# Attention stage: splitting the per-tile front and tile routines so that the transposes of indices and weights run one step later, after the next tile's gathered products

A Trainium2 kernel in raw Bass, reviewed for correctness before it was run.

## The reference

~~~python
import numpy as np
import jax
import jax.numpy as jnp
def _softmax(x, axis=-1):
    return jax.nn.softmax(x, axis=axis)
def _gelu(x):
    return jax.nn.gelu(x, approximate=True)
def _silu(x):
    return jax.nn.silu(x)
def _sigmoid(x):
    return jax.nn.sigmoid(x)
def _layernorm(x, axis=-1, eps=1e-05):
    m = jnp.mean(x, axis=axis, keepdims=True)
    v = jnp.var(x, axis=axis, keepdims=True)
    return (x - m) / jnp.sqrt(v + eps)
def _scatter_add(tgt, idx, src, axis=0):
    return tgt.at[idx].add(src)
def _segment_sum(src, seg, n):
    return jax.ops.segment_sum(src, seg, n)
kernel_name = 'mk_audio_tower_d1_tok_audfeat256_r4_81ca60'
def setup_inputs(seed: int=0):
    np.random.seed(seed)
    _w = jnp.asarray
    def _rec_inputs():
        import jax
        import jax.numpy as jnp
        _rk = jax.random.key(seed)
        x = 7.22013e-05 + 1.00017 * jax.random.normal(jax.random.fold_in(_rk, 1), (16, 750, 64), jnp.float32)
        return x
    x = _rec_inputs()
    def _L0_tok_setup():
        import jax, jax.numpy as jnp
        import numpy as np
        B, T, D = (8, 1024, 64)
        N_RECUR = 2
        TW = 15
        STRIDE = 2
        key = jax.random.key(seed)
        ks = jax.random.split(key, 8)
        glorot = (2.0 / (D + D)) ** 0.5
        X = jax.random.normal(ks[0], (B, T, D), dtype=jnp.float32)
        W_in = jax.random.normal(ks[1], (N_RECUR, D, D), dtype=jnp.float32) * glorot
        b_in = jax.random.normal(ks[2], (N_RECUR, D), dtype=jnp.float32) * 0.05
        W_out = jax.random.normal(ks[3], (N_RECUR, D, D), dtype=jnp.float32) * glorot
        b_out = jax.random.normal(ks[4], (N_RECUR, D), dtype=jnp.float32) * 0.05
        core_diag = jnp.ones((D,), dtype=jnp.float32)
        conv_filter = jax.random.normal(ks[5], (TW,), dtype=jnp.float32) * (2.0 / (TW + 1)) ** 0.5
        return {'X': X, 'W_in': W_in, 'b_in': b_in, 'W_out': W_out, 'b_out': b_out, 'core_diag': core_diag, 'conv_filter': conv_filter, 'stride': STRIDE}
    _L0_tok_all = _L0_tok_setup()
    _L0_tok_in = {k: v for k, v in _L0_tok_all.items() if k in ('W_in', 'b_in', 'W_out', 'b_out', 'core_diag', 'conv_filter')}
    del _L0_tok_all
    def _L0_attn_setup():
        import jax, jax.numpy as jnp
        import numpy as np
        B, S, D = (32, 512, 64)
        LN_EPS = 1e-05
        def layer_norm(x, g, b):
            mu = jnp.mean(x, axis=-1, keepdims=True)
            var = jnp.mean(jnp.square(x - mu), axis=-1, keepdims=True)
            return (x - mu) * jax.lax.rsqrt(var + LN_EPS) * g + b
        def gru_scan(x, w_ih, w_hh, b_ih, b_hh):
            H = w_hh.shape[1]
            xp = jnp.einsum('bsd,hd->bsh', x, w_ih) + b_ih
            xp = jnp.swapaxes(xp, 0, 1)
            h0 = jnp.zeros((x.shape[0], H), x.dtype)
            def step(h, xt):
                gh = h @ w_hh.T + b_hh
                r = jax.nn.sigmoid(xt[:, :H] + gh[:, :H])
                z = jax.nn.sigmoid(xt[:, H:2 * H] + gh[:, H:2 * H])
                n = jnp.tanh(xt[:, 2 * H:] + r * gh[:, 2 * H:])
                h_new = (1.0 - z) * n + z * h
                return (h_new, h_new)
            _, ys = jax.lax.scan(step, h0, xp)
            return jnp.swapaxes(ys, 0, 1)
        key = jax.random.key(seed)
        ks = jax.random.split(key, 16)
        s = 1.0 / np.sqrt(D)
        u = lambda k, shape: jax.random.uniform(k, shape, jnp.float32, -s, s)
        return {'x': jax.random.normal(ks[0], (B, S, D), jnp.float32), 'ln_g': jnp.ones((D,), jnp.float32), 'ln_b': jnp.zeros((D,), jnp.float32), 'fwd_w_ih': u(ks[1], (3 * D, D)), 'fwd_w_hh': u(ks[2], (3 * D, D)), 'fwd_b_ih': u(ks[3], (3 * D,)), 'fwd_b_hh': u(ks[4], (3 * D,)), 'rev_w_ih': u(ks[5], (3 * D, D)), 'rev_w_hh': u(ks[6], (3 * D, D)), 'rev_b_ih': u(ks[7], (3 * D,)), 'rev_b_hh': u(ks[8], (3 * D,)), 'gate_w': u(ks[9], (D, 2 * D)), 'gate_b': u(ks[10], (D,)), 'out_w': u(ks[11], (D, D)), 'out_b': u(ks[12], (D,))}
    _L0_attn_all = _L0_attn_setup()
    _L0_attn_in = {k: v for k, v in _L0_attn_all.items() if k in ('ln_g', 'ln_b', 'fwd_w_ih', 'fwd_w_hh', 'fwd_b_ih', 'fwd_b_hh', 'rev_w_ih', 'rev_w_hh', 'rev_b_ih', 'rev_b_hh', 'gate_w', 'gate_b', 'out_w', 'out_b')}
    del _L0_attn_all
    def _L0_ffn_setup():
        import jax, jax.numpy as jnp
        import numpy as np
        DIM = 64
        HEADS = 8
        NUM_KEYS = 64
        NUM_KV = NUM_KEYS ** 2
        PK_TOPK = 16
        FINAL_TOPK = 16
        DIM_KEY = DIM // 2
        P = 2
        def _pk(x, Wq_pk, pk_keys):
            b, n, _ = x.shape
            q = (x @ Wq_pk).reshape(b, n, P, HEADS, DIM_KEY).transpose(2, 0, 1, 3, 4)
            sim = jnp.einsum('pbnhd,pkhd->pbnhk', q, pk_keys)
            scores, idx = jax.lax.top_k(sim, PK_TOPK)
            idx0 = idx[0]
            idx1 = idx[1] * NUM_KEYS
            index = (idx0[..., :, None] + idx1[..., None, :]).reshape(b, n, HEADS, PK_TOPK * PK_TOPK)
            score = (scores[0][..., :, None] + scores[1][..., None, :]).reshape(b, n, HEADS, PK_TOPK * PK_TOPK)
            final_scores, pk_idx = jax.lax.top_k(score, FINAL_TOPK)
            final_indices = jnp.take_along_axis(index, pk_idx, axis=-1)
            final_scores = jax.nn.softmax(final_scores, axis=-1)
            return (final_scores, final_indices)
        key = jax.random.key(seed)
        ks = jax.random.split(key, 7)
        b, n = (2, 256)
        std = 0.02
        x = jax.random.normal(ks[0], (b, n, DIM), dtype=jnp.float32)
        Wq_pk = jax.random.normal(ks[1], (DIM, P * HEADS * DIM_KEY), dtype=jnp.float32) * std
        pk_keys = jax.random.normal(ks[2], (P, NUM_KEYS, HEADS, DIM_KEY), dtype=jnp.float32) * std
        Wq = jax.random.normal(ks[3], (DIM, HEADS * DIM), dtype=jnp.float32) * std
        keys_table = jax.random.normal(ks[4], (NUM_KV * HEADS, DIM), dtype=jnp.float32) * std
        values_table = jax.random.normal(ks[5], (NUM_KV * HEADS, DIM), dtype=jnp.float32) * std
        Wo = jax.random.normal(ks[6], (DIM * HEADS, DIM), dtype=jnp.float32) * std
        return {'x': x, 'Wq_pk': Wq_pk, 'pk_keys': pk_keys, 'Wq': Wq, 'keys_table': keys_table, 'values_table': values_table, 'Wo': Wo}
    _L0_ffn_all = _L0_ffn_setup()
    _L0_ffn_in = {k: v for k, v in _L0_ffn_all.items() if k in ('Wq_pk', 'pk_keys', 'Wq', 'keys_table', 'values_table', 'Wo')}
    del _L0_ffn_all
    return {'x': x, 'L0_tok_W_in': _L0_tok_in['W_in'], 'L0_tok_b_in': _L0_tok_in['b_in'], 'L0_tok_W_out': _L0_tok_in['W_out'], 'L0_tok_b_out': _L0_tok_in['b_out'], 'L0_tok_core_diag': _L0_tok_in['core_diag'], 'L0_tok_conv_filter': _L0_tok_in['conv_filter'], 'L0_attn_ln_g': _L0_attn_in['ln_g'], 'L0_attn_ln_b': _L0_attn_in['ln_b'], 'L0_attn_fwd_w_ih': _L0_attn_in['fwd_w_ih'], 'L0_attn_fwd_w_hh': _L0_attn_in['fwd_w_hh'], 'L0_attn_fwd_b_ih': _L0_attn_in['fwd_b_ih'], 'L0_attn_fwd_b_hh': _L0_attn_in['fwd_b_hh'], 'L0_attn_rev_w_ih': _L0_attn_in['rev_w_ih'], 'L0_attn_rev_w_hh': _L0_attn_in['rev_w_hh'], 'L0_attn_rev_b_ih': _L0_attn_in['rev_b_ih'], 'L0_attn_rev_b_hh': _L0_attn_in['rev_b_hh'], 'L0_attn_gate_w': _L0_attn_in['gate_w'], 'L0_attn_gate_b': _L0_attn_in['gate_b'], 'L0_attn_out_w': _L0_attn_in['out_w'], 'L0_attn_out_b': _L0_attn_in['out_b'], 'L0_ffn_Wq_pk': _L0_ffn_in['Wq_pk'], 'L0_ffn_pk_keys': _L0_ffn_in['pk_keys'], 'L0_ffn_Wq': _L0_ffn_in['Wq'], 'L0_ffn_keys_table': _L0_ffn_in['keys_table'], 'L0_ffn_values_table': _L0_ffn_in['values_table'], 'L0_ffn_Wo': _L0_ffn_in['Wo']}
def reference(x, L0_tok_W_in, L0_tok_b_in, L0_tok_W_out, L0_tok_b_out, L0_tok_core_diag, L0_tok_conv_filter, L0_attn_ln_g, L0_attn_ln_b, L0_attn_fwd_w_ih, L0_attn_fwd_w_hh, L0_attn_fwd_b_ih, L0_attn_fwd_b_hh, L0_attn_rev_w_ih, L0_attn_rev_w_hh, L0_attn_rev_b_ih, L0_attn_rev_b_hh, L0_attn_gate_w, L0_attn_gate_b, L0_attn_out_w, L0_attn_out_b, L0_ffn_Wq_pk, L0_ffn_pk_keys, L0_ffn_Wq, L0_ffn_keys_table, L0_ffn_values_table, L0_ffn_Wo):
    import jax
    import jax.numpy as jnp
    def _L0_tok_ref(X, W_in, b_in, W_out, b_out, core_diag, conv_filter, stride):
        import jax, jax.numpy as jnp
        import numpy as np
        B, T, D = (8, 1024, 64)
        N_RECUR = 2
        TW = 15
        STRIDE = 2
        out = X
        for i in range(W_in.shape[0]):
            out = jnp.tanh(out @ W_in[i] + b_in[i])
        out = jnp.abs(core_diag)[None, None, :] * out * out
        n = W_out.shape[0]
        for i in range(n):
            out = jnp.tanh(out @ W_out[n - 1 - i] + b_out[n - 1 - i])
        tw = conv_filter.shape[0]
        pad = tw // 2
        out = jnp.pad(out, ((0, 0), (pad, pad), (0, 0)))
        d = out.shape[-1]
        kernel = jnp.broadcast_to(conv_filter[:, None, None], (tw, 1, d))
        out_pool = jax.lax.conv_general_dilated(out, kernel, window_strides=(stride,), padding='VALID', dimension_numbers=('NWC', 'WIO', 'NWC'), feature_group_count=d)
        return out_pool
    def _L0_attn_ref(x, ln_g, ln_b, fwd_w_ih, fwd_w_hh, fwd_b_ih, fwd_b_hh, rev_w_ih, rev_w_hh, rev_b_ih, rev_b_hh, gate_w, gate_b, out_w, out_b):
        import jax, jax.numpy as jnp
        import numpy as np
        B, S, D = (32, 512, 64)
        LN_EPS = 1e-05
        def layer_norm(x, g, b):
            mu = jnp.mean(x, axis=-1, keepdims=True)
            var = jnp.mean(jnp.square(x - mu), axis=-1, keepdims=True)
            return (x - mu) * jax.lax.rsqrt(var + LN_EPS) * g + b
        def gru_scan(x, w_ih, w_hh, b_ih, b_hh):
            H = w_hh.shape[1]
            xp = jnp.einsum('bsd,hd->bsh', x, w_ih) + b_ih
            xp = jnp.swapaxes(xp, 0, 1)
            h0 = jnp.zeros((x.shape[0], H), x.dtype)
            def step(h, xt):
                gh = h @ w_hh.T + b_hh
                r = jax.nn.sigmoid(xt[:, :H] + gh[:, :H])
                z = jax.nn.sigmoid(xt[:, H:2 * H] + gh[:, H:2 * H])
                n = jnp.tanh(xt[:, 2 * H:] + r * gh[:, 2 * H:])
                h_new = (1.0 - z) * n + z * h
                return (h_new, h_new)
            _, ys = jax.lax.scan(step, h0, xp)
            return jnp.swapaxes(ys, 0, 1)
        residual = x
        xn = layer_norm(x, ln_g, ln_b)
        fwd_out = gru_scan(xn, fwd_w_ih, fwd_w_hh, fwd_b_ih, fwd_b_hh)
        rev_out = gru_scan(xn[:, ::-1], rev_w_ih, rev_w_hh, rev_b_ih, rev_b_hh)[:, ::-1]
        g = jax.nn.sigmoid(jnp.concatenate([fwd_out, rev_out], axis=-1) @ gate_w.T + gate_b)
        combined = g * fwd_out + (1.0 - g) * rev_out
        out = combined @ out_w.T + out_b
        return out + residual
    def _L0_ffn_ref(x, Wq_pk, pk_keys, Wq, keys_table, values_table, Wo):
        import jax, jax.numpy as jnp
        import numpy as np
        DIM = 64
        HEADS = 8
        NUM_KEYS = 64
        NUM_KV = NUM_KEYS ** 2
        PK_TOPK = 16
        FINAL_TOPK = 16
        DIM_KEY = DIM // 2
        P = 2
        def _pk(x, Wq_pk, pk_keys):
            b, n, _ = x.shape
            q = (x @ Wq_pk).reshape(b, n, P, HEADS, DIM_KEY).transpose(2, 0, 1, 3, 4)
            sim = jnp.einsum('pbnhd,pkhd->pbnhk', q, pk_keys)
            scores, idx = jax.lax.top_k(sim, PK_TOPK)
            idx0 = idx[0]
            idx1 = idx[1] * NUM_KEYS
            index = (idx0[..., :, None] + idx1[..., None, :]).reshape(b, n, HEADS, PK_TOPK * PK_TOPK)
            score = (scores[0][..., :, None] + scores[1][..., None, :]).reshape(b, n, HEADS, PK_TOPK * PK_TOPK)
            final_scores, pk_idx = jax.lax.top_k(score, FINAL_TOPK)
            final_indices = jnp.take_along_axis(index, pk_idx, axis=-1)
            final_scores = jax.nn.softmax(final_scores, axis=-1)
            return (final_scores, final_indices)
        b, n, d = x.shape
        q = (x @ Wq).reshape(b, n, HEADS, DIM) * DIM ** (-0.5)
        kv_scores, indices = _pk(x, Wq_pk, pk_keys)
        offsets = jnp.arange(HEADS, dtype=indices.dtype) * NUM_KV
        ind = indices + offsets[None, None, :, None]
        k = jnp.einsum('bnhk,bnhkd->bnhd', kv_scores, keys_table[ind])
        v = jnp.einsum('bnhk,bnhkd->bnhd', kv_scores, values_table[ind])
        sim = jnp.einsum('bihd,bjhd->bhij', q, k)
        neg = -jnp.finfo(sim.dtype).max
        causal = jnp.tril(jnp.ones((n, n), dtype=bool))
        sim = jnp.where(causal, sim, neg)
        attn = jax.nn.softmax(sim, axis=-1)
        out = jnp.einsum('bhij,bjhd->bhid', attn, v)
        out = out.transpose(0, 2, 1, 3).reshape(b, n, HEADS * DIM)
        return out @ Wo
    h = _L0_tok_ref(x, L0_tok_W_in, L0_tok_b_in, L0_tok_W_out, L0_tok_b_out, L0_tok_core_diag, L0_tok_conv_filter, 2)
    h = h + _L0_attn_ref(_layernorm(h, axis=-1), L0_attn_ln_g, L0_attn_ln_b, L0_attn_fwd_w_ih, L0_attn_fwd_w_hh, L0_attn_fwd_b_ih, L0_attn_fwd_b_hh, L0_attn_rev_w_ih, L0_attn_rev_w_hh, L0_attn_rev_b_ih, L0_attn_rev_b_hh, L0_attn_gate_w, L0_attn_gate_b, L0_attn_out_w, L0_attn_out_b)
    h = h + _L0_ffn_ref(_layernorm(h, axis=-1), L0_ffn_Wq_pk, L0_ffn_pk_keys, L0_ffn_Wq, L0_ffn_keys_table, L0_ffn_values_table, L0_ffn_Wo)
    return h
_drawn_inputs = setup_inputs
def setup_inputs(seed=0):
    import zlib
    import numpy as np
    out = dict(_drawn_inputs(seed))
    spreads = {'L0_tok_core_diag': (1.0, 0.2), 'L0_attn_ln_g': (1.0, 0.6), 'L0_attn_ln_b': (0.0, 0.558)}
    factors = {'L0_attn_fwd_w_hh': 2.907,
     'L0_attn_fwd_b_ih': 5.897,
     'L0_attn_fwd_b_hh': 8.0,
     'L0_attn_rev_w_hh': 3.361,
     'L0_attn_rev_b_ih': 4.79,
     'L0_attn_rev_b_hh': 8.0,
     'L0_attn_gate_b': 8.0,
     'L0_ffn_Wq_pk': 8.0,
     'L0_ffn_pk_keys': 8.0,
     'L0_ffn_Wq': 64.0,
     'L0_ffn_keys_table': 64.0,
     'L0_ffn_values_table': 8.0,
     'L0_ffn_Wo': 8.0}
    for name, (base, spread) in spreads.items():
        noise = np.random.default_rng([zlib.crc32(name.encode()), seed]).standard_normal(out[name].shape)
        drawn = base * np.exp(spread * noise) if base else spread * noise
        out[name] = jnp.asarray(drawn.astype(out[name].dtype))
    for name, factor in factors.items():
        out[name] = (out[name] * factor).astype(out[name].dtype)
    return out
~~~

## The kernel before

This version passed the check below.

Parts that the change does not touch are left out, as marked.

~~~python
from contextlib import ExitStack
import numpy as np
import concourse.bass as bass
from concourse import mybir
ALU = mybir.AluOpType
ACT = mybir.ActivationFunctionType
AX_X = mybir.AxisListType.X
F32 = mybir.dt.float32
U32 = mybir.dt.uint32
B, T_IN, D = 16, 750, 64
TAPS, STRIDE = 15, 2
T = (T_IN - 1) // STRIDE + 1
PAD = TAPS // 2
PAIRS = B // 2
H, K, NK = 8, 16, 64
TT = 125
NT = T // TT
BLK = T_IN // TT
EPS = 1e-5
LOWEST = -3.0e38
HK = H * K
SEGMENTS = []
for _a in range(K):
    _nb = K // (_a + 1)
    if SEGMENTS and SEGMENTS[-1][2] == _nb:
        SEGMENTS[-1][1] += 1
    else:
        SEGMENTS.append([_a, 1, _nb])
CAND = sum(na * nb for _, na, nb in SEGMENTS)
GROUP = 5
NG = TT // GROUP
FIELDS = [
# ... lines 33 to 36 left out
EARLY = [
# ... lines 38 to 40 left out
WIDTH = sum(w for _, w in FIELDS)
EARLY_WIDTH = sum(w for _, w in EARLY)
V_BTOK, V_CORE, V_LNG, V_LNB, V_FILT = 0, 4, 5, 6, 7
V_BIH = V_FILT + TAPS
V_BHH = V_BIH + 3
V_GATEB = V_BHH + 3
V_OUTB = V_GATEB + 1
V_EPS = V_OUTB + 1
# ... lines 49 to 54 left out
def build(nc, x, pack, early, table, out):
    resid = nc.dram_tensor("resid", (B, D, T), F32).ap()
    with ExitStack() as ctx:
        cst = ctx.enter_context(nc.sbuf_tensor("cst", [128, WIDTH], F32))
        hist = ctx.enter_context(nc.sbuf_tensor("hist", [128, T, B], F32))
        keymat = ctx.enter_context(nc.sbuf_tensor("keymat", [64, 1024], F32))
        ps = ctx.enter_context(nc.psum_tensor("ps", [128, 8, 512], F32))
        col = fields(cst, FIELDS)
        with ExitStack() as until_gru:
            def sb(name, shape):
                return until_gru.enter_context(nc.sbuf_tensor(name, shape, F32))
# ... lines 66 to 74 left out
def token_mixer(nc, x, packs, csts, col, derived, steps, resid, ps):
    vec = col["vecs"]
    with ExitStack() as ctx:
        def sb(name, shape):
            return ctx.enter_context(nc.sbuf_tensor(name, shape, F32))
        def sem(name):
            return ctx.enter_context(nc.semaphore(name))
# ... lines 82 to 219 left out
        def _(dve):
            dve.wait_ge(s_cst, 32)
            nc.vector.tensor_tensor(derived[:, 0:3], vec[:, V_BIH:V_BIH + 3], vec[:, V_BHH:V_BHH + 3], ALU.add).then_inc(s_setup, 1)
            dve.wait_ge(s_setup, 2)
            nc.vector.tensor_scalar(derived[:, 3:4], derived[:, 1:2], -1.0, None, ALU.mult).then_inc(s_xn, 2)
            nc.vector.nop().then_inc(s_cen, 2)
            nc.vector.nop().then_inc(s_put, 2)
# ... lines 227 to 229 left out
            with dve.Fori(0, PAIRS // 2) as g:
# ... lines 231 to 241 left out
                for k in range(TAPS):
                    for u in range(2):
                        taps = padded[u][:, k:k + 2 * T - 1:STRIDE]
                        f = vec[:, V_FILT + k:V_FILT + k + 1]
                        done = s_nrm if k == TAPS - 1 else s_dve
                        if k == 0:
                            dve.wait_ge(s_th, g * 8 + (6 + u + 1))
                            nc.vector.tensor_scalar(hT[u][:, :], taps, f, None, ALU.mult).then_inc(done, 1)
                        else:
                            dve.wait_ge(s_dve, g * (2 * TAPS) + (2 * (k - 1) + u + 1))
                            nc.vector.scalar_tensor_tensor(hT[u][:, :], taps, f, hT[u][:, :],
# ... lines 253 to 280 left out
UNROLL = 22
def gru(nc, col, derived, steps, hist, ps):
    vec = col["vecs"]
    with ExitStack() as ctx:
        def sb(name, shape):
            return ctx.enter_context(nc.sbuf_tensor(name, shape, F32))
        def sem(name):
            return ctx.enter_context(nc.semaphore(name))
# ... lines 289 to 291 left out
        rn = sb("r_times_n", [128, 2, B])
        pre = sb("n_before_tanh", [128, 2, B])
        n = sb("n", [128, 2, B])
        m = sb("m", [128, 2, B])
# ... lines 296 to 303 left out
        rounds = (T - 1) // UNROLL
        assert rounds * UNROLL == T - 1 and UNROLL % 2 == 0
        def run(eng, step):
            step(0, 0, True)
            with eng.Fori(0, rounds) as i:
                for j in range(UNROLL):
                    step(i * UNROLL + (j + 1), (j + 1) % 2, False)
        @block.tensor
        def _(pe):
            def step(s, k, first):
                xs = steps[:, bass.ds(s, 1), :].rearrange("p o b -> p (o b)")
                bank = [ps[:, 4 * k + q, 0:B] for q in range(4)]
                if first:
# ... lines 317 to 319 left out
                    return
                nc.tensor.matmul(bank[0], wih[0], xs, start=True, stop=False)
                nc.tensor.matmul(bank[3], wih[2], xs, start=True, stop=True)
                nc.tensor.matmul(bank[1], wih[1], xs, start=True, stop=False)
                pe.wait_ge(s_zh, s)
                nc.tensor.matmul(bank[0], whh[0], zh[:, 1 - k, :], start=False, stop=False)
                nc.tensor.matmul(bank[2], whh[2], zh[:, 1 - k, :], start=True, stop=False)
                nc.tensor.matmul(bank[1], whh[1], zh[:, 1 - k, :], start=False, stop=False)
                pe.wait_ge(s_m, s)
                nc.tensor.matmul(bank[0], whh[0], m[:, 1 - k, :], start=False, stop=True).then_inc(s_r, 1)
                nc.tensor.matmul(bank[2], whh[2], m[:, 1 - k, :], start=False, stop=True).then_inc(s_n, 1)
                nc.tensor.matmul(bank[1], whh[1], m[:, 1 - k, :], start=False, stop=True).then_inc(s_z, 1)
            run(pe, step)
        @block.scalar
        def _(act):
            def step(s, k, first):
# ... lines 336 to 339 left out
                act.wait_ge(s_pre, s + 1)
                nc.scalar.activation(n[:, k, :], pre[:, k, :], ACT.Tanh, bias=vec[:, V_BIH + 2:V_BIH + 3]).then_inc(s_ns, 1)
            run(act, step)
        @block.vector
        def _(dve):
            def step(s, k, first):
                dve.wait_ge(s_rs, s + 1)
                dve.wait_ge(s_n, s + 1)
                if first:
                    nc.vector.tensor_scalar(rn[:, k, :], r[:, k, :], vec[:, V_BHH + 2:V_BHH + 3], None, ALU.mult).then_inc(s_rn, 1)
                else:
                    nc.vector.scalar_tensor_tensor(rn[:, k, :], ps[:, 4 * k + 2, 0:B], vec[:, V_BHH + 2:V_BHH + 3], r[:, k, :],
                                                   ALU.add, ALU.mult).then_inc(s_rn, 1)
                dve.wait_ge(s_rn, s + 1)
                nc.vector.tensor_tensor(pre[:, k, :], rn[:, k, :], ps[:, 4 * k + 3, 0:B], ALU.add).then_inc(s_pre, 1)
                dve.wait_ge(s_zs, s + 1)
                if first:
                    nc.vector.memset(zh[:, k, :], 0.0).then_inc(s_zh, 1)
                else:
                    dve.wait_ge(s_h, s)
                    nc.vector.tensor_tensor(zh[:, k, :], z[:, k, :], hist[:, bass.ds(s - 1, 1), :].rearrange("p o b -> p (o b)"),
# ... lines 361 to 367 left out
                nc.vector.tensor_tensor(hist[:, bass.ds(s, 1), :].rearrange("p o b -> p (o b)"), m[:, k, :], zh[:, k, :],
                                        ALU.add).then_inc(s_h, 1)
            run(dve, step)
def turn_and_fold(nc, col, states, hist, keymat, ps):
    with nc.semaphore("b_key_product") as s_mm, nc.semaphore("b_copied") as s_cp, nc.Block() as block:
# ... lines 373 to 386 left out
            nc.vector.tensor_copy(hist[64:128], states[64:128, ::-1, :]).then_inc(s_cp, 1)
            dve.wait_ge(s_cp, 3)
def attention(nc, cst, keymat, table, out, resid, hist, ps):
    vec = cst["vecs"]
    ident = cst["ident"]
    with ExitStack() as ctx:
        def sb(name, shape, dt=F32):
            return ctx.enter_context(nc.sbuf_tensor(name, shape, dt))
        def sem(name):
            return ctx.enter_context(nc.semaphore(name))
        rows = sb("rows", [128, TT, 2 * D])
        wmat = sb("wmat", [128, TT, H])
        wT = sb("wT", [128, NT, TT])
        idxT = sb("idxT", [128, NT, TT], U32)
        kvT = sb("kvT", [128, H, T])
        vout = sb("vout", [TT, NT, H * D])
        resb = sb("resb", [64, T])
        gate = sb("gate", [64, T])
        mix = sb("mix", [64, T])
        cen = sb("cen", [64, T])
        pre_h, pre_u = sb("pre_h", [64, T]), sb("pre_u", [64, T])
        cur_h, cur_u = sb("cur_h", [64, T]), sb("cur_u", [64, T])
        sc = sb("sc", [TT, 16, NK])
        top = sb("top", [TT, 16, K])
        topi = sb("topi", [TT, 16, K], U32)
        topf = sb("topf", [TT, 16, K])
        cs = sb("cs", [TT, H, CAND])
        ci = sb("ci", [TT, H, CAND])
        fin = sb("fin", [TT, H, K])
        posi = sb("posi", [TT, H, K], U32)
        posf = sb("posf", [TT, H, K])
        hot = sb("hot", [TT, 2, K, CAND])
        idxf = sb("idxf", [TT, H, K])
        ew = sb("ew", [TT, H, K])
        esum = sb("esum", [TT, H])
        qt = sb("qt", [64, H, TT])
        sm = sb("sm", [TT, 2, T])
        prob = sb("prob", [TT, 2, T])
        probT = sb("probT", [TT, T])
        dg = sb("dg", [TT, 2, TT])
        mx = sb("mx", [TT, 4, H])
        osb = sb("osb", [TT, D])
        s_rb = sem("c_resid_loaded")
        s_p1, s_pg, s_pt, s_po, s_ph = (sem(n) for n in ("c_gate_products", "c_gate", "c_mix", "c_out_product", "c_h"))
        s_pm, s_pc, s_pq, s_pv, s_psd, s_pu = (sem(n) for n in ("c_mean", "c_centred", "c_squared", "c_variance", "c_deviation", "c_u"))
        s_passed = sem("c_passed")
        s_chain = sem("c_pre_vector_chain")
        s_cur = sem("c_row_promoted")
        s_fs, s_fsc, s_fk = sem("c_score_product"), sem("c_scores_copied"), sem("c_scores_used")
        s_fd = sem("c_front_vector_chain")
        s_hot = sem("c_one_hot_chain")
        s_few, s_fexp = sem("c_exponents_ready"), sem("c_exponentials")
        s_fi, s_ft, s_fT = sem("c_indices_and_weights"), sem("c_turned"), sem("c_turned_copied")
        s_g = [sem(f"c_gathered{g}") for g in range(NG)]
        s_wm, s_rf, s_ke = sem("c_weight_matrix"), sem("c_row_slots_used"), sem("c_kv_copied")
        s_av, s_avc, s_aq, s_aqc = sem("c_vout_product"), sem("c_vout_copied"), sem("c_q_product"), sem("c_q_copied")
        s_s, s_sm, s_nm, s_e = sem("c_sim"), sem("c_sim_masked"), sem("c_max_negated"), sem("c_exp")
        s_ri, s_dg, s_tp, s_tpc = sem("c_sum_inverted"), sem("c_scaled_identity"), sem("c_probs_turned"), sem("c_probs_copied")
        s_o, s_osb, s_out = sem("c_out_summed"), sem("c_out_copied"), sem("c_out_stored")
        block = ctx.enter_context(nc.Block())
        def run(eng, pre, front, promote, tile):
            pre(0)
            for c in range(NT):
                front(c, 0, c)
            with eng.Fori(0, B - 1) as n:
                promote(n)
                for c in range(NT):
                    tile(n * NT + c, n, c, n * NT + (c + NT))
                    if c == 0:
                        pre(n + 1)
                    front(n * NT + (c + NT), n + 1, c)
            promote(B - 1)
            for c in range(NT):
                tile((B - 1) * NT + c, B - 1, c, B * NT)
        def settle(eng):
            eng.sem_inc(s_passed, 1)
        @block.sync
        def _(sp):
            sp.dma_start(resb[:], resid[0]).then_inc(s_rb, 16)
            def stores(n):
                for c in range(NT):
                    sp.wait_ge(s_osb, n * NT + (c + 2))
                    dst = out[bass.ds(n, 1), c * TT:(c + 1) * TT, :] if not isinstance(n, int) else out[n:n + 1, c * TT:(c + 1) * TT, :]
                    sp.dma_start(dst.rearrange("o t d -> (o t) d"), osb[:]).then_inc(s_out, 16)
            with sp.Fori(0, B - 1) as n:
                sp.wait_ge(s_ph, n + 1)
                sp.dma_start(resb[:], resid[bass.ds(n + 1, 1)].rearrange("o d t -> (o d) t")).then_inc(s_rb, 16)
                stores(n)
            stores(B - 1)
            sp.wait_ge(s_out, 16 * (B * NT + 1))
        @block.gpsimd
        def _(pool):
            with pool.Fori(0, B) as n:
                for c in range(NT):
                    pool.wait_ge(s_fT, n * NT + (c + 1))
                    for g in range(NG):
                        pool.wait_ge(s_rf, n * (NT * NG) + (c * NG + g + 1))
                        settle(pool)
                        for t in range(g * GROUP, (g + 1) * GROUP):
                            nc.gpsimd.indirect_dma_start(
                                out=rows[:, t, :], out_offset=None, in_=table[:, :],
                                in_offset=bass.IndirectOffsetOnAxis(ap=idxT[:, c, t:t + 1], axis=0),
                            ).then_inc(s_g[g], 16)
        @block.tensor
        def _(pe):
            def mm(out_, lhsT, rhs, start=True, stop=True):
                return nc.tensor.matmul(out_, lhsT, rhs, start=start, stop=stop)
            nc.tensor.nop().then_inc(s_rf, NG)
            def pre(b):
                hb = hist[:, :, bass.ds(b, 1)] if not isinstance(b, int) else hist[:, :, b:b + 1]
                hb = hb.rearrange("p t o -> p (t o)")
                mm(ps[0:64, 2, 0:T], cst["gatew"], hb)
                mm(ps[0:64, 3, 0:T], cst["diff"], hb)
                mm(ps[0:64, 4, 0:T], cst["pickrev"], hb).then_inc(s_p1, 1)
                pe.wait_ge(s_pt, b + 1)
                settle(pe)
                mm(ps[0:64, 5, 0:T], cst["outw"][0:64], mix[:]).then_inc(s_po, 1)
                pe.wait_ge(s_ph, b + 1)
                settle(pe)
                mm(ps[0:64, 2, 0:T], cst["mean"][0:64, 0:64], pre_h[:]).then_inc(s_pm, 1)
                pe.wait_ge(s_pq, b + 1)
                settle(pe)
                mm(ps[0:64, 3, 0:T], cst["mean"][0:64, 0:64], gate[:]).then_inc(s_pv, 1)
            def front(f, b, c):
                pe.wait_ge(s_pu, b + 1)
                if not (isinstance(f, int) and f == 0):
                    pe.wait_ge(s_fT, f)
                mm(ps[0:TT, 2, :], pre_u[:, c * TT:(c + 1) * TT], keymat[:, 0:512])
                mm(ps[0:TT, 3, :], pre_u[:, c * TT:(c + 1) * TT], keymat[:, 512:1024]).then_inc(s_fs, 1)
                pe.wait_ge(s_fi, f + 1)
                nc.tensor.transpose(ps[:, 2, 0:TT], idxf[:].rearrange("p h k -> p (h k)"), ident[0:TT, 0:TT])
                nc.tensor.transpose(ps[:, 2, 128:128 + TT], ew[:].rearrange("p h k -> p (h k)"),
                                    ident[0:TT, 0:TT]).then_inc(s_ft, 1)
            def promote(n):
                pass
            def tile(q, n, c, fronts):
                pe.wait_ge(s_wm, q + 1)
                pe.wait_ge(s_ke, q + 1)
                for g in range(NG):
                    pe.wait_ge(s_g[g], (q + 1) * (16 * GROUP))
                    for t in range(g * GROUP, (g + 1) * GROUP):
                        last = mm(ps[:, t // 64, (t % 64) * H:(t % 64 + 1) * H], rows[:, t, :], wmat[:, t, :])
                    last.then_inc(s_rf, 1)
                pe.wait_ge(s_ke, q + 2)
                for h in range(H):
                    last = mm(ps[0:TT, 6, h * D:(h + 1) * D], kvT[64:128, h, c * TT:(c + 1) * TT],
                              cst["wo"][64:128, h * D:(h + 1) * D])
                last.then_inc(s_av, 1)
                pe.wait_ge(s_cur, n + 1)
                pe.wait_ge(s_fT, fronts)
                settle(pe)
                for h in range(H):
                    last = mm(ps[0:64, 2 + h // 4, (h % 4) * TT:(h % 4 + 1) * TT], cst["wq"][0:64, h * D:(h + 1) * D],
                              cur_u[:, c * TT:(c + 1) * TT])
                last.then_inc(s_aq, 1)
                pe.wait_ge(s_aqc, q + 1)
                def sim(h):
                    if h >= 2:
                        pe.wait_ge(s_sm, q * H + (h - 1))
                    mm(ps[0:TT, 4 + h % 2, 0:(c + 1) * TT], qt[:, h, :], kvT[0:64, h, 0:(c + 1) * TT]).then_inc(s_s, 1)
                sim(0)
                for h in range(H):
                    if h + 1 < H:
                        sim(h + 1)
                    pe.wait_ge(s_dg, q * H + (h + 1))
                    if h == 0:
                        pe.wait_ge(s_avc, q + 1)
                    for j in range(c + 1):
                        last = mm(ps[0:TT, 6, j * TT:(j + 1) * TT], prob[:, h % 2, j * TT:(j + 1) * TT], dg[:, h % 2, :])
                    last.then_inc(s_tp, 1)
                    pe.wait_ge(s_tpc, q * H + (h + 1))
                    if h == 0:
                        pe.wait_ge(s_osb, q + 1)
                    for j in range(c + 1):
                        mm(ps[0:TT, 7, 0:D], probT[:, j * TT:(j + 1) * TT], vout[:, j, h * D:(h + 1) * D],
                           start=(h == 0 and j == 0), stop=False)
                mm(ps[0:TT, 7, 0:D], cur_h[:, c * TT:(c + 1) * TT], ident[0:64, 0:D], start=False).then_inc(s_o, 1)
            run(pe, pre, front, promote, tile)
        @block.scalar
        def _(act):
            def pre(b):
                act.wait_ge(s_p1, b + 1)
                nc.scalar.activation(gate[:], ps[0:64, 2, 0:T], ACT.Sigmoid, bias=vec[0:64, V_GATEB:V_GATEB + 1]).then_inc(s_pg, 1)
                act.wait_ge(s_pc, b + 1)
                nc.scalar.activation(gate[:], cen[:], ACT.Square).then_inc(s_pq, 1)
                act.wait_ge(s_pv, b + 1)
                nc.scalar.activation(mix[:], ps[0:64, 3, 0:T], ACT.Sqrt, bias=vec[0:64, V_EPS:V_EPS + 1]).then_inc(s_psd, 1)
            def front(f, b, c):
                act.wait_ge(s_fs, f + 1)
                if not (isinstance(f, int) and f == 0):
                    act.wait_ge(s_fk, f)
                flat = sc[:].rearrange("p g k -> p (g k)")
                nc.scalar.copy(flat[:, 0:512], ps[0:TT, 2, :])
                nc.scalar.copy(flat[:, 512:1024], ps[0:TT, 3, :]).then_inc(s_fsc, 1)
                act.wait_ge(s_few, f + 1)
                nc.scalar.activation(ew[:], ew[:], ACT.Exp).then_inc(s_fexp, 1)
            def promote(n):
                act.wait_ge(s_pu, n + 1)
                if not isinstance(n, int):
                    act.wait_ge(s_o, n * NT + 1)
                else:
                    act.wait_ge(s_o, n * NT + 1)
                nc.scalar.copy(cur_h[:], pre_h[:])
                nc.scalar.copy(cur_u[:], pre_u[:]).then_inc(s_cur, 1)
            def tile(q, n, c, fronts):
                act.wait_ge(s_rf, q * NG + 2 * NG)
                dst = kvT[:, :, c * TT:(c + 1) * TT]
                nc.scalar.copy(dst[:, :, 0:64], ps[:, 0, :].rearrange("p (t h) -> p h t", h=H))
                nc.scalar.copy(dst[:, :, 64:TT], ps[:, 1, 0:(TT - 64) * H].rearrange("p (t h) -> p h t", h=H)).then_inc(s_ke, 1)
                act.wait_ge(s_av, q + 1)
                nc.scalar.copy(vout[:, c, :], ps[0:TT, 6, :]).then_inc(s_avc, 1)
                act.wait_ge(s_aq, q + 1)
                for j in range(2):
                    last = nc.scalar.mul(qt[:, 4 * j:4 * j + 4, :], ps[0:64, 2 + j, 0:4 * TT].rearrange("p (h t) -> p h t", h=4), D ** -0.5)
                last.then_inc(s_aqc, 1)
                J = (c + 1) * TT
                for h in range(H):
                    act.wait_ge(s_nm, q * H + (h + 1))
                    if h >= 2:
                        act.wait_ge(s_tp, q * H + (h - 1))
                    nc.scalar.activation(prob[:, h % 2, 0:J], sm[:, h % 2, 0:J], ACT.Exp, bias=mx[:, 1, h:h + 1],
                                         accum_out=mx[:, 2, h:h + 1]).then_inc(s_e, 1)
                    act.wait_ge(s_tp, q * H + (h + 1))
                    nc.scalar.copy(probT[:, 0:J], ps[0:TT, 6, 0:J]).then_inc(s_tpc, 1)
                act.wait_ge(s_o, q + 2)
                act.wait_ge(s_out, q * 16 + 16)
                nc.scalar.copy(osb[:], ps[0:TT, 7, 0:D]).then_inc(s_osb, 1)
            run(act, pre, front, promote, tile)
        @block.vector
        def _(dve):
            nc.vector.nop().then_inc(s_ke, 1)
            nc.vector.nop().then_inc(s_osb, 1)
            nc.vector.nop().then_inc(s_o, 1)
            nc.vector.nop().then_inc(s_out, 16)
            def pre(b):
                dve.wait_ge(s_pg, b + 1)
                nc.vector.tensor_tensor(mix[:], gate[:], ps[0:64, 3, 0:T], ALU.mult).then_inc(s_chain, 1)
                dve.wait_ge(s_chain, b * 3 + 1)
                nc.vector.tensor_tensor(mix[:], mix[:], ps[0:64, 4, 0:T], ALU.add).then_inc(s_pt, 1)
                dve.wait_ge(s_po, b + 1)
                dve.wait_ge(s_rb, b * 16 + 16)
                if not (isinstance(b, int) and b == 0):
                    dve.wait_ge(s_cur, b)
                nc.vector.scalar_tensor_tensor(pre_h[:], ps[0:64, 5, 0:T], vec[0:64, V_OUTB:V_OUTB + 1], resb[:],
                                               ALU.add, ALU.add).then_inc(s_ph, 1)
                dve.wait_ge(s_ph, b + 1)
                dve.wait_ge(s_pm, b + 1)
                nc.vector.tensor_tensor(cen[:], pre_h[:], ps[0:64, 2, 0:T], ALU.subtract).then_inc(s_pc, 1)
                dve.wait_ge(s_psd, b + 1)
                nc.vector.reciprocal(mix[:], mix[:]).then_inc(s_chain, 1)
                dve.wait_ge(s_pc, b + 1)
                dve.wait_ge(s_chain, b * 3 + 2)
                nc.vector.tensor_tensor(pre_u[:], cen[:], mix[:], ALU.mult).then_inc(s_pu, 1)
                nc.vector.nop().then_inc(s_chain, 1)
            LINKS = 18
            def front(f, b, c):
                count = [0]
                def link(ins):
                    count[0] += 1
                    ins.then_inc(s_fd, 1)
                    dve.wait_ge(s_fd, f * LINKS + count[0])
                def top16(values, best, where, groups):
                    settle(dve)
                    for g in range(groups):
                        last = nc.vector.max(best[:, g, 0:8], values[:, g, :])
                    link(last)
                    settle(dve)
                    for g in range(groups):
                        nc.vector.max_index(where[:, g, 0:8], best[:, g, 0:8], values[:, g, :])
                    for g in range(groups):
                        last = nc.vector.match_replace(values[:, g, :], best[:, g, 0:8], values[:, g, :], LOWEST)
                    link(last)
                    settle(dve)
                    for g in range(groups):
                        last = nc.vector.max(best[:, g, 8:16], values[:, g, :])
                    link(last)
                    settle(dve)
                    for g in range(groups):
                        last = nc.vector.max_index(where[:, g, 8:16], best[:, g, 8:16], values[:, g, :])
                    return last
                dve.wait_ge(s_fsc, f + 1)
                top16(sc, top, topi, 16).then_inc(s_fk, 1)
                dve.wait_ge(s_fk, f + 1)
                link(nc.vector.tensor_copy(topf[:], topi[:]))
                nc.vector.tensor_tensor(topf[:, 0:H, :], topf[:, 0:H, :],
                                        cst["headoff"][0:TT].unsqueeze(2).broadcast_to([TT, H, K]), ALU.add)
                link(nc.vector.tensor_scalar(topf[:, H:, :], topf[:, H:, :], float(NK), None, ALU.mult))
                for src, dst in ((top, cs), (topf, ci)):
                    at = 0
                    for a, na, nb in SEGMENTS:
                        o = dst[:, :, at:at + na * nb]
                        x0, x1 = src[:, 0:H, a:a + na], src[:, H:2 * H, 0:nb]
                        if na > 1 and nb > 1:
                            o = o.rearrange("p h (a b) -> p h a b", b=nb)
                            x0 = x0.unsqueeze(3).broadcast_to([TT, H, na, nb])
                            x1 = x1.unsqueeze(2).broadcast_to([TT, H, na, nb])
                        elif nb > 1:
                            x0 = x0.broadcast_to([TT, H, nb])
                        else:
                            x1 = x1.broadcast_to([TT, H, na])
                        last = nc.vector.tensor_tensor(o, x0, x1, ALU.add)
                        at += na * nb
                link(last)
                link(top16(cs, fin, posi, H))
                nc.vector.tensor_tensor(ew[:], fin[:], fin[:, :, 0:1].broadcast_to([TT, H, K]), ALU.subtract).then_inc(s_few, 1)
                link(nc.vector.tensor_copy(posf[:], posi[:]))
                for h in range(0, H, 2):
                    nc.vector.tensor_tensor(hot[:], posf[:, h:h + 2, :].unsqueeze(3).broadcast_to([TT, 2, K, CAND]),
                                            cst["iota"][0:TT].unsqueeze(1).unsqueeze(1).broadcast_to([TT, 2, K, CAND]),
                                            ALU.is_equal).then_inc(s_hot, 1)
                    dve.wait_ge(s_hot, f * 12 + (3 * (h // 2) + 1))
                    nc.vector.tensor_tensor(hot[:], hot[:], ci[:, h:h + 2, :].unsqueeze(2).broadcast_to([TT, 2, K, CAND]),
                                            ALU.mult).then_inc(s_hot, 1)
                    dve.wait_ge(s_hot, f * 12 + (3 * (h // 2) + 2))
                    nc.vector.tensor_reduce(idxf[:, h:h + 2, :], hot[:], AX_X, ALU.add).then_inc(s_hot, 1)
                    dve.wait_ge(s_hot, f * 12 + (3 * (h // 2) + 3))
                dve.wait_ge(s_fexp, f + 1)
                link(nc.vector.tensor_reduce(esum[:], ew[:], AX_X, ALU.add))
                link(nc.vector.reciprocal(esum[:], esum[:]))
                nc.vector.tensor_tensor(ew[:], ew[:], esum[:].unsqueeze(2).broadcast_to([TT, H, K]), ALU.mult).then_inc(s_fi, 1)
                while count[0] < LINKS:
                    count[0] += 1
                    nc.vector.nop().then_inc(s_fd, 1)
                dve.wait_ge(s_ft, f + 1)
                if isinstance(b, int) is False:
                    dve.wait_ge(s_rf, f * NG - (NT - 2) * NG)
                nc.vector.tensor_copy(idxT[:, c, :], ps[:, 2, 0:TT])
                nc.vector.tensor_copy(wT[:, c, :], ps[:, 2, 128:128 + TT]).then_inc(s_fT, 1)
            def promote(n):
                pass
            def tile(q, n, c, fronts):
                dve.wait_ge(s_rf, q * NG + NG)
                dve.wait_ge(s_fT, fronts)
                nc.vector.tensor_tensor(wmat[:], wT[:, c, :].unsqueeze(2).broadcast_to([128, TT, H]),
                                        cst["mask8"].unsqueeze(1).broadcast_to([128, TT, H]), ALU.mult).then_inc(s_wm, 1)
                J = (c + 1) * TT
                mask = cst["causal"][0:TT, T - c * TT:T + TT]
                def scaled_identity(h):
                    dve.wait_ge(s_e, q * H + (h + 1))
                    nc.vector.reciprocal(mx[:, 3, h:h + 1], mx[:, 2, h:h + 1]).then_inc(s_ri, 1)
                    dve.wait_ge(s_ri, q * H + (h + 1))
                    if h >= 2:
                        dve.wait_ge(s_tp, q * H + (h - 1))
                    nc.vector.tensor_scalar(dg[:, h % 2, :], ident[0:TT, 0:TT], mx[:, 3, h:h + 1], None,
                                            ALU.mult).then_inc(s_dg, 1)
                for h in range(H):
                    dve.wait_ge(s_s, q * H + (h + 1))
                    if h >= 2:
                        dve.wait_ge(s_e, q * H + (h - 1))
                    settle(dve)
                    nc.vector.tensor_tensor_reduce(sm[:, h % 2, 0:J], ps[0:TT, 4 + h % 2, 0:J], mask, 1.0, LOWEST,
                                                   ALU.add, ALU.max, mx[:, 0, h:h + 1]).then_inc(s_sm, 1)
                    dve.wait_ge(s_sm, q * H + (h + 1))
                    nc.vector.tensor_scalar(mx[:, 1, h:h + 1], mx[:, 0, h:h + 1], -1.0, None, ALU.mult).then_inc(s_nm, 1)
                    if h >= 1:
                        scaled_identity(h - 1)
                scaled_identity(H - 1)
            run(dve, pre, front, promote, tile)
def kernel(**inputs):
    from concourse.bacc import Bacc
    from concourse.bass_utils import run_bass_kernel_spmd
    pack, early = pack_constants(inputs)
    table = np.concatenate([inputs["L0_ffn_keys_table"], inputs["L0_ffn_values_table"]], axis=1)
    arrays = {"x_dram": np.ascontiguousarray(inputs["x"]), "pack_dram": pack, "early_dram": early,
              "table_dram": np.ascontiguousarray(table)}
    nc = Bacc("TRN2", target_bir_lowering=False, num_devices=1)
    args = [nc.dram_tensor(name, a.shape, mybir.dt.from_np(a.dtype), kind="ExternalInput").ap()
            for name, a in arrays.items()]
    result = nc.dram_tensor("out_dram", (B, T, D), F32, kind="ExternalOutput").ap()
    build(nc, *args, result)
    r = run_bass_kernel_spmd(nc, [arrays], core_ids=[0])
    return r.results[0]["out_dram"]
def pack_constants(inputs):
    w = {k[3:]: np.asarray(v) for k, v in inputs.items() if k != "x"}
    def two(a, b):
        z = np.zeros((128, 128), np.float32)
        z[0:64, 0:64], z[64:, 64:] = a, b
        return z
    def low(a):
        z = np.zeros((128, a.shape[1]), np.float32)
        z[0:a.shape[0]] = a
        return z
    def both(v):
        return np.concatenate([v, v])[:, None]
    f = {"ident": np.eye(128, dtype=np.float32)}
    f["mean"] = two(np.full((64, 64), 1 / 64, np.float32), np.full((64, 64), 1 / 64, np.float32))
    f["win0"] = two(w["tok_W_in"][0], w["tok_W_in"][0])
    f["win1"] = two(w["tok_W_in"][1], w["tok_W_in"][1])
    f["wout1"] = two(w["tok_W_out"][1], w["tok_W_out"][1])
    f["wout0"] = two(w["tok_W_out"][0], w["tok_W_out"][0])
    vec = [both(w["tok_b_in"][0]), both(w["tok_b_in"][1]), both(w["tok_b_out"][1]), both(w["tok_b_out"][0]),
           both(w["tok_core_diag"]), both(w["attn_ln_g"]), both(w["attn_ln_b"]),
           np.broadcast_to(w["tok_conv_filter"], (128, TAPS))]
    for side in ("ih", "hh"):
        for g in range(3):
            vec.append(np.concatenate([w[f"attn_fwd_b_{side}"][g * 64:(g + 1) * 64],
                                       w[f"attn_rev_b_{side}"][g * 64:(g + 1) * 64]])[:, None])
    vec += [low(w["attn_gate_b"][:, None]), low(w["attn_out_b"][:, None]),
            np.full((128, 1), EPS, np.float32)]
    f["vecs"] = np.concatenate(vec, axis=1)
    for side in ("ih", "hh"):
        f["w" + side] = np.concatenate(
            [two(w[f"attn_fwd_w_{side}"][g * 64:(g + 1) * 64].T, w[f"attn_rev_w_{side}"][g * 64:(g + 1) * 64].T)
             for g in range(3)], axis=1)
    f["gatew"] = w["attn_gate_w"].T
    eye = np.eye(64, dtype=np.float32)
    f["diff"] = np.concatenate([eye, -eye])
    f["pickrev"] = np.concatenate([0 * eye, eye])
    f["outw"] = low(w["attn_out_w"].T)
    f["mask8"] = np.repeat(np.eye(H, dtype=np.float32), K, axis=0)
    f["iota"] = np.broadcast_to(np.arange(CAND, dtype=np.float32), (128, CAND))
    tri = np.where(np.arange(128)[:, None] >= np.arange(TT)[None], 0.0, LOWEST).astype(np.float32)
    f["causal"] = np.concatenate([np.zeros((128, T), np.float32), tri], axis=1)
    f["headoff"] = np.broadcast_to(np.arange(H, dtype=np.float32) * NK * NK, (128, H))
    qpk = w["ffn_Wq_pk"].T.reshape(4, 128, 64)
    f["wqpkT"] = np.concatenate(list(qpk), axis=1)
    keys = np.zeros((2, 2, 4, 32, 4, 64), np.float32)
    for h in range(4):
# ... lines 805 to 814 left out
~~~

## The change

The change takes the transposes of `idxf` and `ew`, and the copies into `idxT` and `wT`, out of `front` into a new `turn`. It also divides `tile` into `gathered` and `attend`. The new `run` issues `turn` for front f after `gathered` of tile f-2, so the tensor engine can start a tile's row products without first waiting for the long top-k and one-hot chain of the preceding front. The gather indices are still ready about two tiles ahead, and the results should not change.

~~~diff
--- before.py
+++ after.py
@@ -443,22 +443,29 @@
         s_s, s_sm, s_nm, s_e = sem("c_sim"), sem("c_sim_masked"), sem("c_max_negated"), sem("c_exp")
         s_ri, s_dg, s_tp, s_tpc = sem("c_sum_inverted"), sem("c_scaled_identity"), sem("c_probs_turned"), sem("c_probs_copied")
         s_o, s_osb, s_out = sem("c_out_summed"), sem("c_out_copied"), sem("c_out_stored")
         block = ctx.enter_context(nc.Block())
-        def run(eng, pre, front, promote, tile):
+        def run(eng, pre, front, turn, promote, gathered, attend):
             pre(0)
             for c in range(NT):
                 front(c, 0, c)
+                if c < NT - 1:
+                    turn(c, c)
             with eng.Fori(0, B - 1) as n:
                 promote(n)
                 for c in range(NT):
-                    tile(n * NT + c, n, c, n * NT + (c + NT))
+                    gathered(n * NT + c, c)
+                    turn(n * NT + (c + NT - 1), (c + NT - 1) % NT)
+                    attend(n * NT + c, n, c, n * NT + (c + NT))
                     if c == 0:
                         pre(n + 1)
                     front(n * NT + (c + NT), n + 1, c)
             promote(B - 1)
             for c in range(NT):
-                tile((B - 1) * NT + c, B - 1, c, B * NT)
+                gathered((B - 1) * NT + c, c)
+                if c == 0:
+                    turn(B * NT - 1, NT - 1)
+                attend((B - 1) * NT + c, B - 1, c, B * NT)
         def settle(eng):
             eng.sem_inc(s_passed, 1)
         @block.sync
         def _(sp):
@@ -512,29 +519,29 @@
                 if not (isinstance(f, int) and f == 0):
                     pe.wait_ge(s_fT, f)
                 mm(ps[0:TT, 2, :], pre_u[:, c * TT:(c + 1) * TT], keymat[:, 0:512])
                 mm(ps[0:TT, 3, :], pre_u[:, c * TT:(c + 1) * TT], keymat[:, 512:1024]).then_inc(s_fs, 1)
+            def turn(f, c):
                 pe.wait_ge(s_fi, f + 1)
                 nc.tensor.transpose(ps[:, 2, 0:TT], idxf[:].rearrange("p h k -> p (h k)"), ident[0:TT, 0:TT])
                 nc.tensor.transpose(ps[:, 2, 128:128 + TT], ew[:].rearrange("p h k -> p (h k)"),
                                     ident[0:TT, 0:TT]).then_inc(s_ft, 1)
-            def promote(n):
-                pass
-            def tile(q, n, c, fronts):
+            def gathered(q, c):
                 pe.wait_ge(s_wm, q + 1)
                 pe.wait_ge(s_ke, q + 1)
                 for g in range(NG):
                     pe.wait_ge(s_g[g], (q + 1) * (16 * GROUP))
                     for t in range(g * GROUP, (g + 1) * GROUP):
                         last = mm(ps[:, t // 64, (t % 64) * H:(t % 64 + 1) * H], rows[:, t, :], wmat[:, t, :])
                     last.then_inc(s_rf, 1)
+            def attend(q, n, c, turned):
                 pe.wait_ge(s_ke, q + 2)
                 for h in range(H):
                     last = mm(ps[0:TT, 6, h * D:(h + 1) * D], kvT[64:128, h, c * TT:(c + 1) * TT],
                               cst["wo"][64:128, h * D:(h + 1) * D])
                 last.then_inc(s_av, 1)
                 pe.wait_ge(s_cur, n + 1)
-                pe.wait_ge(s_fT, fronts)
+                pe.wait_ge(s_fT, turned)
                 settle(pe)
                 for h in range(H):
                     last = mm(ps[0:64, 2 + h // 4, (h % 4) * TT:(h % 4 + 1) * TT], cst["wq"][0:64, h * D:(h + 1) * D],
                               cur_u[:, c * TT:(c + 1) * TT])
@@ -560,9 +567,9 @@
                     for j in range(c + 1):
                         mm(ps[0:TT, 7, 0:D], probT[:, j * TT:(j + 1) * TT], vout[:, j, h * D:(h + 1) * D],
                            start=(h == 0 and j == 0), stop=False)
                 mm(ps[0:TT, 7, 0:D], cur_h[:, c * TT:(c + 1) * TT], ident[0:64, 0:D], start=False).then_inc(s_o, 1)
-            run(pe, pre, front, promote, tile)
+            run(pe, pre, front, turn, lambda n: None, gathered, attend)
         @block.scalar
         def _(act):
             def pre(b):
                 act.wait_ge(s_p1, b + 1)
@@ -581,19 +588,17 @@
                 act.wait_ge(s_few, f + 1)
                 nc.scalar.activation(ew[:], ew[:], ACT.Exp).then_inc(s_fexp, 1)
             def promote(n):
                 act.wait_ge(s_pu, n + 1)
-                if not isinstance(n, int):
-                    act.wait_ge(s_o, n * NT + 1)
-                else:
-                    act.wait_ge(s_o, n * NT + 1)
+                act.wait_ge(s_o, n * NT + 1)
                 nc.scalar.copy(cur_h[:], pre_h[:])
                 nc.scalar.copy(cur_u[:], pre_u[:]).then_inc(s_cur, 1)
-            def tile(q, n, c, fronts):
+            def gathered(q, c):
                 act.wait_ge(s_rf, q * NG + 2 * NG)
                 dst = kvT[:, :, c * TT:(c + 1) * TT]
                 nc.scalar.copy(dst[:, :, 0:64], ps[:, 0, :].rearrange("p (t h) -> p h t", h=H))
                 nc.scalar.copy(dst[:, :, 64:TT], ps[:, 1, 0:(TT - 64) * H].rearrange("p (t h) -> p h t", h=H)).then_inc(s_ke, 1)
+            def attend(q, n, c, turned):
                 act.wait_ge(s_av, q + 1)
                 nc.scalar.copy(vout[:, c, :], ps[0:TT, 6, :]).then_inc(s_avc, 1)
                 act.wait_ge(s_aq, q + 1)
                 for j in range(2):
@@ -610,9 +615,9 @@
                     nc.scalar.copy(probT[:, 0:J], ps[0:TT, 6, 0:J]).then_inc(s_tpc, 1)
                 act.wait_ge(s_o, q + 2)
                 act.wait_ge(s_out, q * 16 + 16)
                 nc.scalar.copy(osb[:], ps[0:TT, 7, 0:D]).then_inc(s_osb, 1)
-            run(act, pre, front, promote, tile)
+            run(act, pre, front, lambda f, c: None, promote, gathered, attend)
         @block.vector
         def _(dve):
             nc.vector.nop().then_inc(s_ke, 1)
             nc.vector.nop().then_inc(s_osb, 1)
@@ -706,20 +711,20 @@
                 nc.vector.tensor_tensor(ew[:], ew[:], esum[:].unsqueeze(2).broadcast_to([TT, H, K]), ALU.mult).then_inc(s_fi, 1)
                 while count[0] < LINKS:
                     count[0] += 1
                     nc.vector.nop().then_inc(s_fd, 1)
+            def turn(f, c):
                 dve.wait_ge(s_ft, f + 1)
-                if isinstance(b, int) is False:
+                if not (isinstance(f, int) and f < NT):
                     dve.wait_ge(s_rf, f * NG - (NT - 2) * NG)
                 nc.vector.tensor_copy(idxT[:, c, :], ps[:, 2, 0:TT])
                 nc.vector.tensor_copy(wT[:, c, :], ps[:, 2, 128:128 + TT]).then_inc(s_fT, 1)
-            def promote(n):
-                pass
-            def tile(q, n, c, fronts):
+            def gathered(q, c):
                 dve.wait_ge(s_rf, q * NG + NG)
-                dve.wait_ge(s_fT, fronts)
+                dve.wait_ge(s_fT, q + 1)
                 nc.vector.tensor_tensor(wmat[:], wT[:, c, :].unsqueeze(2).broadcast_to([128, TT, H]),
                                         cst["mask8"].unsqueeze(1).broadcast_to([128, TT, H]), ALU.mult).then_inc(s_wm, 1)
+            def attend(q, n, c, turned):
                 J = (c + 1) * TT
                 mask = cst["causal"][0:TT, T - c * TT:T + TT]
                 def scaled_identity(h):
                     dve.wait_ge(s_e, q * H + (h + 1))
@@ -740,9 +745,9 @@
                     nc.vector.tensor_scalar(mx[:, 1, h:h + 1], mx[:, 0, h:h + 1], -1.0, None, ALU.mult).then_inc(s_nm, 1)
                     if h >= 1:
                         scaled_identity(h - 1)
                 scaled_identity(H - 1)
-            run(dve, pre, front, promote, tile)
+            run(dve, pre, front, turn, lambda n: None, gathered, attend)
 def kernel(**inputs):
     from concourse.bacc import Bacc
     from concourse.bass_utils import run_bass_kernel_spmd
     pack, early = pack_constants(inputs)
~~~

## The check

The check is the build for the chip, then a run in the instruction-level simulator with its race detector on. The run must end, and the outputs must be finite and agree with the reference within bounds. The ways it can end:

A. it passes
B. a data race: two accesses to the same memory (SBUF, PSUM or DRAM) that nothing orders, a PSUM bank conflict among them
C. a semaphore race: a wait that different increments can meet, or an increment or clear that is not ordered with a wait and can change what the wait sees
D. deadlock or hang: instructions wait on each other for ever, whether the build finds the cycle, the simulator stops, or the run times out
E. NaN or inf turns up in an output or on the way
F. wrong values: finite, but they differ from the reference by more than the check allows
G. a read of memory that was never written or still holds another tile's data, or an access out of bounds
H. the build refuses the kernel: no space, an operand or instruction that the hardware rules do not allow, or a check of the builder such as low-precision accumulation
I. the chip stops the program with an error

## The review, before the run

Constants: NT=3, NG=25, B=16, 48 tiles. With q = 3n+c, every engine runs `gathered(q)`, `turn(q+2)`, `attend(q)`, a `pre` when c=0, then `front(q+3)`. The prologue turns 0 and 1, and the loop turns 2 to 46. The epilogue turns 47 through `turn(B * NT - 1, NT - 1)`. Each front is turned once and in order. Slot `(c + NT - 1) % NT` gives 2, 0, 1, which equals f mod 3.

**`idxT`, `wT` reuse (the riskiest).** `turn(f)` overwrites the slot of tile f-3.
- The vector engine waits `s_rf >= f*25 - 25`. `s_rf` is 25 from the opening nop plus 25 per gathered tile, so f-2 tiles, 0 to f-3, are finished.
- The tensor engine waited on every `s_g` of those tiles, so their gathers have read `idxT`. It also waited on `s_wm`, so `wmat` has been built from `wT`.
- At f=2 the wait is 25, already met. At f=47 it is 1150 = 25 + 45*25.
- The skip `f < NT` with an int covers only turns 0 and 1, which write fresh slots.

**Readers of the new slots.** The pool waits `s_fT >= q+1`. The vector engine's `gathered` now also waits `s_fT, q + 1`, which means turn(q), issued two steps earlier. That is the slot it reads.

**`idxf`, `ew`.** These now stay live from the end of `front(f)` until `turn(f)`. Only `gathered` and `promote` come between, and they touch `wmat`, `kvT`, `cur_h` and `cur_u`. `front(f+1)` rewrites them only after the vector engine has passed `dve.wait_ge(s_ft, f + 1)`. The scalar engine's Exp follows `s_few`, so it is ordered too.

**PSUM bank 2.**
- Scores of front f are copied out under `s_fsc`, which precedes `s_fi`. The transposes wait on `s_fi`.
- `gathered` uses banks 0 and 1 only.
- The q product in `attend` waits `s_fT >= q+3`, exactly turn(q+2).
- `front(q+3)` waits the same count, and `s_aqc` covers the scalar reads of banks 2 and 3.
- `pre` follows `attend`, so bank 2 is drained.
- In the epilogue `turned` is 48, reached at turn(47), before attend(45).

**Banks 0 and 1, and `kvT`.** `s_ke >= q+1` before the products and `s_rf >= (q+2)*25` before the copies are unchanged.

**Deadlock.**
- Tensor `gathered(q)` needs `wmat` (tile q-1 finished), `s_ke` from scalar `gathered(q-1)`, and gathers that need turn(q) from step q-2.
- `turn(q+2)` needs `s_fi` from front(q+2), which all engines issue in step q-1.
- Vector `turn` then waits for the tensor transposes, which wait on nothing behind it.
- Scalar `gathered(q)` needs only tensor `gathered(q)`.
- All engines share one order and no cycle appears. The pool's last wait on `s_fT`, `s_fT >= 48`, is met at c=0 of the epilogue, before it is needed for tile 47.

**Semaphore races.** `s_fT` is raised only by the vector engine, and `s_rf` and `s_ft` only by the tensor engine. All three are monotone. The opening nops on `s_ke` and `s_o` precede the first waits as before. `s_passed` has several writers, but no wait appears in the code shown.

**Same-engine hazards.** Removing `dve.wait_ge(s_fT, fronts)` from the vector tile loses nothing. The vector engine's `attend` uses `sm`, `mx`, `dg` and banks 4 and 5, none written by `turn`. `s_fd` still advances exactly 18 per front.

**Build.** Argument order in the three `run` calls matches the new signature. `J`, `mask` and `dst` stay in the function that uses them, and shapes are untouched. Each `settle` stays before the same instruction.

**Numerics.** The operations and their inputs are the same.

The place that deserves the least trust is the slot reuse in `turn`, where the wait count was derived for the older position of the copies. It comes out exact.

Chances: A 0.91, B 0.03, C 0.01, D 0.02, E 0.005, F 0.01, G 0.005, H 0.01, I 0.00.

Forecast: A

## The result

The version passed the check.

## Why

Every front f is turned exactly once and in order. The prologue turns 0 and 1. The loop, with q = 3n + c from 0 to 44, turns q + 2, which is 2 to 46. The epilogue turns 47 under `if c == 0:`. The slot `(c + NT - 1) % NT` gives 2, 0, 1, which is f mod 3. Passing plain `c` there would have put front q + 2 in the slot of tile q, and tile q + 2 would then have read another front's indices, or, for tile 2, a slot never written (not run).

**`idxT` and `wT`.** `turn(q+2)` overwrites the slot of tile q - 1. Its wait, `dve.wait_ge(s_rf, f * NG - (NT - 2) * NG)`, comes to 25q + 25. That is the opening 25 plus q finished tiles, 0 to q - 1. The tensor engine raised those counts only after waiting on `s_g` and `s_wm`, so the gathers had read `idxT` and the vector engine had read `wT`. The vector engine's own `gathered(q)`, just before, waits for the same number with `dve.wait_ge(s_rf, q * NG + NG)`. The reuse is therefore ordered twice.

**The new slot's readers.** The pool waits `s_fT` for q + 1. The vector engine has `dve.wait_ge(s_fT, q + 1)`. The Trainium skill's VectorE page says that the engine's drain does not by itself make a same-engine read after a write safe, and this line supplies a semaphore wait.

The old count could not have stayed on that line. In the vector stream `gathered(q)` stands before `turn(q+2)`, and only q + 2 turns precede it. A wait for q + 3 would have waited for the engine's own later copy, and the kernel would have hung (not run).

**PSUM bank 2.** Four uses follow one another from `front(q+2)` to `attend(q)`.
- The scores are copied out before `s_fsc`, which leads through the vector chain to `s_fi`.
- The transposes wait `pe.wait_ge(s_fi, f + 1)`.
- The vector copies follow `s_ft`.
- The q product waits `pe.wait_ge(s_fT, turned)`, where `turned` is q + 3 in the loop and 48 in the epilogue.

Between a front and its `turn` the tensor engine runs at most `gathered`, which writes banks 0 and 1. With `turned` one lower, the q product could have written bank 2 while the vector engine was copying it (not run).

**`idxf` and `ew`.** They now live across `gathered`, but no routine there touches them. `front(f+1)` rewrites them after the vector engine has passed `dve.wait_ge(s_ft, f + 1)` in `turn(f)`.

**No cycle.** In step q - 1, or in the prologue for q = 0, the tensor, scalar and vector engines issue their part of `front(q+2)`, and nothing in that part waits for step q. The vector engine then builds `wmat`. The tensor engine does the row products, then the transposes. The vector engine copies them, and both go on to `attend(q)`. Each of these waits points to work earlier in this common order. The pool needs turn(q) for tile q, and that was issued in step q - 2, or in the prologue for tiles 0 and 1.

**Not settled.** The evidence is one pass before the change and one after. No run leaves out a single wait, so which waits are indispensable rests on reading. Whether the new order is faster is not shown.

## On a chip

No chip run is shown. The code hands bank 2 between the tensor, scalar and vector engines through semaphores attached to the producing instructions; the Trainium skill's PSUM page says that access by two engines to one bank and quadrant at once raises an error and may return wrong data, so those waits carry the same weight on a chip. Timing on a chip is open too, and nothing shown measures it.

## The review in hindsight

The forecast was right. The deciding step was to fix q = 3n + c and check slot, turn number and `s_fT` count for loop and epilogue, together with the finding that "The q product in `attend` waits `s_fT >= q+3`, exactly turn(q+2)."

Two points are loose. The review gave least trust to the reuse wait in `turn`, but `dve.wait_ge(s_rf, q * NG + NG)` in `gathered(q)` already asks for the same 25q + 25, so that place was covered twice. The sharper place was the changed wait in the vector `gathered`, where keeping the old count would have hung the kernel. The review recorded the new wait but did not work that out.

The intent part also says that the row products can start without waiting for the preceding front's chain. The tensor `gathered(q)` waits on `s_wm`, and the vector engine builds that `wmat` after finishing `front(q+2)` in its own stream, so the chain still comes first. What the change removes from that path is the wait for the transposes and the copies after them. The deadlock paragraph leaves out the same ordering, though its conclusion stands.

## What to carry to other kernels

When a routine is split and one half is moved later in a software pipeline, recompute every wait count from the new position, including waits in engines whose own later instruction supplies the increment. Write down the step number, the slot index and the count for the prologue, one loop trip and the epilogue, and check that each buffer left live across the gap has no writer in between. Keep a semaphore wait or an explicit drain for a same-engine read after a write on VectorE after the move: the Trainium skill's VectorE page states that the DRAIN after every op alone does not make such a read safe.
